# A change to a kernel

A Trainium2 kernel in raw Bass. Each change is traced through the code before it is run; then its result is given, and at the end why.

## The inputs

The reference program's inputs, by name, type and shape:

~~~text
x: float32 [64, 256, 512]
ctx_768: float32 [64, 256, 384]
L0_xattn_W_text: float32 [512, 512]
L0_xattn_b_text: float32 [512]
L0_xattn_W_audio: float32 [384, 512]
L0_xattn_b_audio: float32 [512]
L0_xattn_W_out: float32 [512, 512]
L0_xattn_b_out: float32 [512]
L0_xattn_g1: float32 [512]
L0_xattn_beta1: float32 [512]
L0_xattn_g2: float32 [512]
L0_xattn_beta2: float32 [512]
L0_xattn_g_out: float32 [512]
L0_xattn_beta_out: float32 [512]
~~~

## The kernel

This version passes the check below. Parts that the changes do not touch are left out, as marked.

~~~python
from contextlib import ExitStack
import numpy as np
import concourse.bass as bass
from concourse import mybir
F32 = mybir.dt.float32
F32R = mybir.dt.float32r
ALU = mybir.AluOpType
ACT = mybir.ActivationFunctionType
AX_X = mybir.AxisListType.X
P = 128
EPS = 1e-5
def cross_attention_kernel(nc, x_rows, xT, c_rows, cT, w_text, b_text, w_audio, b_audio, w_out, b_out,
                           g1, beta1, g2, beta2, g_out, beta_out, out):
    N, T, D = x_rows.shape[0], x_rows.shape[2], x_rows.shape[3]
    DC = c_rows.shape[3]
    H = w_text.shape[1]
    NB = 2
    LT = ST = T // NB
    L = S = LT * P
    DT, CT, HT = D // P, DC // P, H // P
    assert D == H == 4 * P and LT == ST == 2 and T == HT == DT and NB * L == 512 and N >= 6 and N % 2 == 0
    SCALE = float(1.0 / np.sqrt(np.float32(H)))
    with ExitStack() as stack:
        def sb(name, shape, dt=F32):
            return stack.enter_context(nc.sbuf_tensor(name, shape, dt))
        def bank(name):
            return stack.enter_context(nc.psum_tensor(name, [P, 512], F32))
        def sem(name):
            return stack.enter_context(nc.semaphore(name))
        ident = sb("ident", [P, P])
        neg_half, neg_one = sb("neg_half", [P, T]), sb("neg_one", [P, 1])
# ... lines 32 to 41 left out
        g1_col, beta1_col = sb("g1_col", [P, HT]), sb("beta1_col", [P, HT])
        g2_col, beta2_col = sb("g2_col", [P, HT]), sb("beta2_col", [P, HT])
        xT_in, cT_in = sb("xT_in", [P, DT, T * P]), sb("cT_in", [P, CT, T * P])
        c_kept = sb("c_kept", [P, T, DC])
        c_hi, c_lo = sb("c_hi", [P, T, DC], F32R), sb("c_lo", [P, T, DC], F32R)
        y_rows = [sb(f"y_rows{n}", [P, T, H]) for n in range(2)]
        xT_hi, xT_lo = sb("xT_hi", [P, DT, T * P], F32R), sb("xT_lo", [P, DT, T * P], F32R)
# ... lines 49 to 53 left out
        probs = sb("probs", [P, T, S])
        pT_hi, pT_lo = sb("pT_hi", [P, NB, ST * L], F32R), sb("pT_lo", [P, NB, ST * L], F32R)
        pcT_hi, pcT_lo = sb("pcT_hi", [P, CT, T * P], F32R), sb("pcT_lo", [P, CT, T * P], F32R)
        k_ssq, q_ssq = sb("k_ssq", [P, T]), sb("q_ssq", [P, T])
        k_ve, q_ve = sb("k_ve", [P, T]), sb("q_ve", [P, T])
        k_rs, q_rs = sb("k_rs", [P, T]), sb("q_rs", [P, T])
        y_bn, y_mv = sb("y_bn", [P, T, 6]), sb("y_mv", [P, T, 2])
        y_sc = sb("y_sc", [P, T, 3])
        row_max, neg_max = sb("row_max", [P, T]), sb("neg_max", [P, T])
        row_sum, row_inv = sb("row_sum", [P, T]), sb("row_inv", [P, T])
        wide = [bank(f"wide{t}") for t in range(T)]
        turn = [bank(f"turn{n}") for n in range(2)]
        score = [bank(f"score{b}") for b in range(NB)]
        wa_stage, wt_stage, wo_stage, waT_stage = k_cols, q_cols, y_rows[1], y_rows[0]
        wa_loaded, wo_loaded, wt_loaded = sem("wa_loaded"), sem("wo_loaded"), sem("wt_loaded")
        columns_loaded, rows_loaded = sem("columns_loaded"), sem("rows_loaded")
        x_loaded, c_loaded = sem("x_loaded"), sem("c_loaded")
        xT_loaded, cT_loaded = sem("xT_loaded"), sem("cT_loaded")
        stored = [sem(f"stored{t}") for t in range(T)]
        passed = sem("passed")
# ... lines 74 to 77 left out
        wt_hi_made, wt_split = sem("wt_hi_made"), sem("wt_split")
# ... lines 79 to 81 left out
        wao_done, wao_hi_made, wao_split = sem("wao_done"), sem("wao_hi_made"), sem("wao_split")
        bao_done, bao_made = sem("bao_done"), sem("bao_made")
        k_done, q_done, out_done = sem("k_done"), sem("q_done"), sem("out_done")
        k_sum_turned, q_sum_turned, pT_done = sem("k_sum_turned"), sem("q_sum_turned"), sem("pT_done")
        k_rs_spread, q_rs_spread = sem("k_rs_spread"), sem("q_rs_spread")
        score_done, pc_done = sem("score_done"), sem("pc_done")
        xT_hi_made, cT_hi_made = sem("xT_hi_made"), sem("cT_hi_made")
        k_centred, k_squared = sem("k_centred"), sem("k_squared")
        q_centred, q_squared, y_normed = sem("q_centred"), sem("q_squared"), sem("y_normed")
        kT_hi_made, qT_hi_made = sem("kT_hi_made"), sem("qT_hi_made")
        probs_made, pT_hi_made, pc_hi_made = sem("probs_made"), sem("pT_hi_made"), sem("pc_hi_made")
        xT_split, cT_split, pT_split, pc_split = sem("xT_split"), sem("cT_split"), sem("pT_split"), sem("pc_split")
        k_added, k_summed, k_ssq_made = sem("k_added"), sem("k_summed"), sem("k_ssq_made")
        q_added, q_summed, q_ssq_made = sem("q_added"), sem("q_summed"), sem("q_ssq_made")
        k_normed, q_normed = sem("k_normed"), sem("q_normed")
        kT_split, qT_split = sem("kT_split"), sem("qT_split")
        y_summed, y_stats, y_moments = sem("y_summed"), sem("y_stats"), sem("y_moments")
        max_made, neg_max_made, sums_inverted = sem("max_made"), sem("neg_max_made"), sem("sums_inverted")
        k_paired, q_paired = sem("k_paired"), sem("q_paired")
        k_var, q_var, y_var = sem("k_var"), sem("q_var"), sem("y_var")
        k_rstd, q_rstd, y_rstd = sem("k_rstd"), sem("q_rstd"), sem("y_rstd")
        y_scales = sem("y_scales")
        c_hi_made, c_split, x_biased = sem("c_hi_made"), sem("c_split"), sem("x_biased")
# ... lines 105 to 107 left out
        def wait(eng, semaphore, value):
            if not isinstance(value, int) or value > 0:
                eng.wait_ge(semaphore, value)
        def wait_apart(eng, semaphore, value):
            if not isinstance(value, int) or value > 0:
                eng.wait_ge(semaphore, value)
                eng.sem_inc(passed, 1)
# ... lines 115 to 124 left out
        def _(sp):
            def load_cT(i):
                sp.dma_start(cT_in[:], cT[i]).then_inc(cT_loaded, 16)
            def load_xT(i):
                sp.dma_start(xT_in[:], xT[i]).then_inc(xT_loaded, 16)
            def load_c(i):
                sp.dma_start(c_kept[:], c_rows[i]).then_inc(c_loaded, 16)
            def load_x(i, odd, t):
                sp.dma_start(y_rows[odd][:, t, :], x_rows[i, :, t, :]).then_inc(x_loaded, 16)
            sp.dma_start(wa_stage[:, 0:CT, :], w_audio.rearrange("(t p) h -> p t h", p=P)).then_inc(wa_loaded, 16)
            load_cT(0)
            columns = [(ba_col, b_audio), (bt_col, b_text), (g1_col, g1), (beta1_col, beta1),
# ... lines 137 to 146 left out
            def store_y(j, odd, t):
                wait_apart(sp, y_ready, T * j + t + 1)
                sp.dma_start(out[j, :, t, :], y_rows[odd][:, t, :]).then_inc(stored[t], 16)
            def step(i, odd, first=False, last=False):
                if not isinstance(i, int) or i >= 2:
                    store_y(i - 2, odd, 2)
                    store_y(i - 2, odd, 3)
                if not first:
                    wait_apart(sp, c_split, T * i)
                load_c(i)
                if not last:
                    wait_apart(sp, cT_split, CT * (i + 1))
                    load_cT(i + 1)
                if first:
                    wait_apart(sp, xT_split, DT)
                    load_xT(1)
                    sp.wait_ge(wao_done, CT)
                elif isinstance(i, int) and i == 1:
                    sp.wait_ge(bao_done, 1)
                for t in range(T):
                    if not isinstance(i, int) or i >= 2:
                        wait_apart(sp, stored[t], 16 * (i - 1))
                    load_x(i, odd, t)
                if not first and not last:
                    wait_apart(sp, xT_split, DT * (i + 1))
                    load_xT(i + 1)
                if not first:
                    store_y(i - 1, 1 - odd, 0)
                    store_y(i - 1, 1 - odd, 1)
            run_steps(sp, step)
            store_y(N - 2, 0, 2)
            store_y(N - 2, 0, 3)
            for t, by, count in ((0, 1, 1), (2, 1, 2), (1, 0, 1), (3, 1, 3)):
                sp.wait_ge(last_ready[by], count)
                sp.dma_start(out[N - 1, :, t, :], y_rows[1][:, t, :]).then_inc(stored[t], 16)
            for t in range(T):
                sp.wait_ge(stored[t], 16 * N)
        @block.tensor
        def _(pe):
# ... lines 186 to 194 left out
            def transposes(to, blocks):
                for m, b in enumerate(blocks):
                    done = nc.tensor.transpose(to[:, m * P:(m + 1) * P], b, ident[:])
                return done
# ... lines 199 to 205 left out
            def project_q(i, h):
                pe.wait_ge(k_centred, HT * i + h + 1)
                cols = slice(h * P, (h + 1) * P)
                terms = [(wt_hi[:, d, cols], wt_lo[:, d, cols], xT_hi[:, d, :], xT_lo[:, d, :]) for d in range(DT)]
                product(wide[h][:], terms, xT_split if h == 0 else None, DT * i).then_inc(q_done, 1)
            def turn_sum(i, to, summed, turned):
                pe.wait_ge(summed, i + 1)
                transposes(to, [square_sum[:, t * P:(t + 1) * P] for t in range(T)]).then_inc(turned, 1)
            def spread_rs(i, to, rs, rstd, spread):
                pe.wait_ge(rstd, i + 1)
                transposes(to, [rs[:, t:t + 1].broadcast_to([P, P]) for t in range(T)]).then_inc(spread, 1)
            def turn_p(j, b):
                pe.wait_ge(probs_made, T * j + LT * (b + 1))
                transposes(turn[b], [probs[:, LT * b + l, s * P:(s + 1) * P] for s in range(ST) for l in range(LT)]
                           ).then_inc(pT_done, 1)
            def scores(i, b, l):
                at = LT * b + l
# ... lines 223 to 250 left out
            def output(j, t):
                for d in range(CT):
                    output_part(j, t, d)
# ... lines 254 to 275 left out
            pe.wait_ge(wa_split, CT)
            def step(i, odd, first=False, last=False):
                j = i - 1
                project_k(i, 0)
                if not first:
                    turn_p(j, 0)
                project_k(i, 1)
                if not first:
                    turn_p(j, 1)
                project_k(i, 2)
                project_k(i, 3)
                if first:
                    pe.wait_ge(wt_split, DT)
                project_q(i, 0)
                if not first:
                    pe.wait_ge(pT_split, NB * j + 1)
                turn_sum(i, turn[0], k_summed, k_sum_turned)
                project_q(i, 1)
                spread_rs(i, turn[0], k_rs, k_rstd, k_rs_spread)
                project_q(i, 2)
                project_q(i, 3)
                if first:
                    fold_weights(0)
                else:
# ... lines 300 to 332 left out
            pe.wait_ge(q_centred, HT * N)
            output(N - 2, T - 1)
            turn_p(N - 1, 1)
            for b in range(NB):
                for d in range(CT):
                    if b == 0 and d == 2:
                        pe.wait_ge(pT_split, NB * (N - 1) + 1)
                    probs_context(N - 1, d, range(b, b + 1))
            for t in range(T):
                output(N - 1, t)
        @block.scalar
        def _(act):
            def xT_high(i, d):
                act.wait_ge(xT_loaded, 16 * (i + 1))
                wait(act, q_done, T * i)
                nc.scalar.copy(xT_hi[:, d, :], xT_in[:, d, :]).then_inc(xT_hi_made, 1)
            def cT_high(i, d):
                act.wait_ge(cT_loaded, 16 * (i + 1))
                wait(act, k_done, T * i)
                nc.scalar.copy(cT_hi[:, d, :], cT_in[:, d, :]).then_inc(cT_hi_made, 1)
            def pT_high(j, b):
                act.wait_ge(pT_done, NB * j + b + 1)
                wait(act, pc_done, CT * j)
                nc.scalar.copy(pT_hi[:, b, :], turn[b][:]).then_inc(pT_hi_made, 1)
            def pc_high(j, d):
                act.wait_ge(pc_done, CT * j + d + 1)
                wait(act, out_done, T * j)
                of = (score[0], score[1], turn[0])[d]
                nc.scalar.copy(pcT_hi[:, d, :], of[:]).then_inc(pc_hi_made, 1)
# ... lines 362 to 365 left out
            def k_centre(i, h):
                wait(act, kT_split, HT * (i - 1) + h + 1)
                wait(act, q_summed, i)
                centre(k_cols, h, bac_col, k_done, i, k_centred, k_squared)
            def q_centre(i, h):
                wait(act, qT_split, HT * (i - 1) + h + 1)
                act.wait_ge(k_summed, i + 1)
                centre(q_cols, h, btc_col, q_done, i, q_centred, q_squared)
            def k_high(i, h):
                act.wait_ge(k_normed, HT * i + h + 1)
                nc.scalar.activation(kT_hi[:, h, :], k_cols[:, h, :], ACT.Identity,
                                     bias=beta2_col[:, h:h + 1]).then_inc(kT_hi_made, 1)
            def q_high(i, h):
                act.wait_ge(q_normed, HT * i + h + 1)
                nc.scalar.activation(qT_hi[:, h, :], q_cols[:, h, :], ACT.Identity,
                                     bias=beta1_col[:, h:h + 1]).then_inc(qT_hi_made, 1)
            def y_norm(j, odd, t):
                act.wait_ge(y_scales, T * j + t + 1)
                nc.scalar.activation(y_rows[odd][:, t, :], y_rows[odd][:, t, :], ACT.Identity,
                                     scale=y_sc[:, t, 0:1], bias=y_sc[:, t, 1:2]).then_inc(y_normed, 1)
            def exponentials(i, b):
# ... lines 387 to 389 left out
                for l in range(LT):
                    at = LT * b + l
                    nc.scalar.activation(probs[:, at, :], score[b][:, l * S:(l + 1) * S], ACT.Exp,
                                         scale=SCALE, bias=neg_max[:, at:at + 1],
                                         accum_out=row_sum[:, at:at + 1]).then_inc(probs_made, 1)
            def wao_high(d):
                act.wait_ge(wao_done, d + 1)
                nc.scalar.copy(wao_hi[:, d, :], wide[d][:]).then_inc(wao_hi_made, 1)
# ... lines 398 to 411 left out
            waT_copy(3)
            act.wait_ge(wa_split, CT)
            act.wait_ge(b_centred, 2)
            def step(i, odd, first=False, last=False):
                j = i - 1
                if not first:
                    pT_high(j, 0)
                k_centre(i, 0)
                if not isinstance(i, int) or i >= 2:
                    y_norm(i - 2, odd, 2)
                if not first:
                    pT_high(j, 1)
                xT_high(i, 0)
                k_centre(i, 1)
                k_centre(i, 2)
                xT_high(i, 1)
                xT_high(i, 2)
                if not isinstance(i, int) or i >= 2:
                    y_norm(i - 2, odd, 3)
                xT_high(i, 3)
                k_centre(i, 3)
                if first:
                    act.wait_ge(wt_split, DT)
                q_centre(i, 0)
                q_centre(i, 1)
                k_high(i, 0)
                k_high(i, 1)
                q_centre(i, 2)
                k_high(i, 2)
                k_high(i, 3)
                q_centre(i, 3)
                if first:
                    wao_high(0)
                    wao_high(1)
                else:
                    for d in range(CT):
                        pc_high(j, d)
                for h in range(HT):
                    q_high(i, h)
                if first:
                    wao_high(2)
                if not last:
                    cT_high(i + 1, 0)
                    cT_high(i + 1, 1)
                    cT_high(i + 1, 2)
                if not first:
                    y_norm(j, 1 - odd, 0)
                exponentials(i, 0)
                if not first:
                    y_norm(j, 1 - odd, 1)
                exponentials(i, 1)
            run_steps(act, step)
            for b in range(NB):
                pT_high(N - 1, b)
            y_norm(N - 2, 0, 2)
            for d in range(CT):
                pc_high(N - 1, d)
            y_norm(N - 2, 0, 3)
# ... lines 470 to 472 left out
        def _(dve):
            def low(to, whole, hi):
                return nc.vector.tensor_tensor(to, whole, hi.bitcast(F32), ALU.subtract)
            def xT_low(i, d):
                dve.wait_ge(xT_hi_made, DT * i + d + 1)
                low(xT_lo[:, d, :], xT_in[:, d, :], xT_hi[:, d, :]).then_inc(xT_split, 1)
            def cT_low(i, d):
                dve.wait_ge(cT_hi_made, CT * i + d + 1)
                low(cT_lo[:, d, :], cT_in[:, d, :], cT_hi[:, d, :]).then_inc(cT_split, 1)
            def pT_low(j, b):
                dve.wait_ge(pT_hi_made, NB * j + b + 1)
                low(pT_lo[:, b, :], turn[b][:], pT_hi[:, b, :]).then_inc(pT_split, 1)
            def pc_low(j, d):
                dve.wait_ge(pc_hi_made, CT * j + d + 1)
                of = (score[0], score[1], turn[0])[d]
                low(pcT_lo[:, d, :], of[:], pcT_hi[:, d, :]).then_inc(pc_split, 1)
            def add_square(i, paired, squared, added):
                dve.wait_ge(paired, i + 1)
                dve.wait_ge(squared, HT * i + 3)
                nc.vector.tensor_tensor(squares[:, 2, :], squares[:, 0, :], squares[:, 2, :],
                                        ALU.add).then_inc(added, 1)
            def sum_squares(i, squared, added, summed, sum_turned, before):
                wait(dve, sum_turned, before)
                dve.wait_ge(added, i + 1)
                dve.wait_ge(squared, HT * (i + 1))
                nc.vector.tensor_tensor(square_sum[:], squares[:, 2, :], squares[:, 3, :],
                                        ALU.add).then_inc(summed, 1)
            def sum_rows(i, of, turned, ssq, made):
                dve.wait_ge(turned, i + 1)
                nc.vector.reduce_sum(ssq[:], of[:].rearrange("p (t f) -> p t f", t=T), AX_X).then_inc(made, 1)
# ... lines 503 to 513 left out
            def k_norm(i, h):
                norm(i, h, turn[0], k_cols, g2_col, k_centred, k_rs_spread, k_normed)
            def q_norm(i, h):
                norm(i, h, turn[1], q_cols, g1_col, q_centred, q_rs_spread, q_normed)
            def k_low(i, h):
                shifted_low(i, h, kT_lo, kT_hi, k_cols, beta2_col, kT_hi_made, kT_split)
# ... lines 520 to 528 left out
            def y_stat(j, odd, t):
                dve.wait_ge(y_summed, T * j + t + 1)
                nc.vector.bn_stats(y_bn[:, t, :], y_rows[odd][:, t, :]).then_inc(y_stats, 1)
            def y_moment(j, t):
                wait_apart(dve, y_stats, T * j + t + 1)
                nc.vector.bn_aggr(y_mv[:, t, :], y_bn[:, t, :]).then_inc(y_moments, 1)
            def maxima(i, b):
                tiles = slice(LT * b, LT * (b + 1))
                dve.wait_ge(score_done, NB * i + b + 1)
                nc.vector.reduce_max(row_max[:, tiles], score[b][:].rearrange("p (l s) -> p l s", l=LT),
                                     AX_X).then_inc(max_made, 1)
                dve.wait_ge(max_made, NB * i + b + 1)
                nc.vector.tensor_scalar(neg_max[:, tiles], row_max[:, tiles], -SCALE, None,
                                        ALU.mult).then_inc(neg_max_made, 1)
            def invert_sums(j):
                dve.wait_ge(probs_made, T * (j + 1))
                nc.vector.reciprocal(row_inv[:], row_sum[:]).then_inc(sums_inverted, 1)
            def finish_last(t):
                rows = y_rows[1][:, t, :]
                dve.wait_ge(y_normed, T * (N - 1) + t + 1)
                nc.vector.tensor_tensor(rows, rows, go_row[:], ALU.mult).then_inc(last_scaled[1], 1)
                dve.wait_ge(last_scaled[1], max(t, 1))
                nc.vector.tensor_tensor(rows, rows, betao_row[:], ALU.add).then_inc(last_ready[1], 1)
# ... lines 552 to 578 left out
            dve.wait_ge(b_mean_made, 1)
            for n, (to, of) in enumerate(((bac_col, ba_col), (btc_col, bt_col))):
                nc.vector.tensor_scalar(to[:], of[:], b_mean[:, n:n + 1], None, ALU.add).then_inc(b_centred, 1)
            dve.wait_ge(wt_loaded, 16)
            weights_means(wt_stage, DT, wt_mean, wt_summed, wt_mean_made)
            def step(i, odd, first=False, last=False):
                j = i - 1
                if not first:
                    invert_sums(j)
                    pT_low(j, 0)
                    pT_low(j, 1)
                xT_low(i, 0)
                if first:
                    for d in range(DT):
                        weights_low(wt_lo, wt_hi, wt_stage, d, wt_mean, wt_hi_made, wt_split)
                xT_low(i, 1)
                xT_low(i, 2)
                add_square(i, k_paired, k_squared, k_added)
                xT_low(i, 3)
                sum_squares(i, k_squared, k_added, k_summed, q_sum_turned, i)
                sum_rows(i, turn[0], k_sum_turned, k_ssq, k_ssq_made)
                k_norm(i, 0)
                k_norm(i, 1)
                k_low(i, 0)
                k_norm(i, 2)
                k_norm(i, 3)
                k_low(i, 1)
                add_square(i, q_paired, q_squared, q_added)
                k_low(i, 2)
                sum_squares(i, q_squared, q_added, q_summed, k_sum_turned, i + 1)
                k_low(i, 3)
                if not first:
                    pc_low(j, 0)
                sum_rows(i, turn[1], q_sum_turned, q_ssq, q_ssq_made)
                if not first:
                    pc_low(j, 1)
                    pc_low(j, 2)
# ... lines 616 to 631 left out
                    y_sum(j, 1 - odd, 1)
                if not last:
                    cT_low(i + 1, 0)
                if not first:
                    y_stat(j, 1 - odd, 0)
                    y_stat(j, 1 - odd, 1)
                    y_moment(j, 0)
                if not last:
                    cT_low(i + 1, 1)
                if not first:
                    y_moment(j, 1)
                    y_sum(j, 1 - odd, 2)
                    if not last:
                        y_sum(j, 1 - odd, 3)
                if not last:
                    cT_low(i + 1, 2)
                maxima(i, 0)
                maxima(i, 1)
                if not first:
                    y_stat(j, 1 - odd, 2)
                    if not last:
                        y_stat(j, 1 - odd, 3)
                    y_moment(j, 2)
                    if not last:
                        y_moment(j, 3)
            run_steps(dve, step)
# ... lines 658 to 673 left out
                finish_last(t)
        @block.gpsimd
        def _(pool):
            def scales(i, t, moments, mv, sc, var, rstd, made):
                at = T * i + t + 1
                wait_apart(pool, moments, at)
                nc.gpsimd.tensor_scalar(sc[:, t, 2:3], mv[:, t, 1:2], EPS, 1.0, ALU.add, ALU.mult).then_inc(var, 1)
                pool.wait_ge(var, at)
                nc.gpsimd.tensor_tensor(sc[:, t, 0:1], sc[:, t, 2:3], neg_half[:, 0:1], ALU.pow).then_inc(rstd, 1)
                wait_apart(pool, rstd, at)
                nc.gpsimd.tensor_scalar(sc[:, t, 1:2], mv[:, t, 0:1], sc[:, t, 0:1], neg_one[:, 0:1],
                                        ALU.mult, ALU.mult).then_inc(made, 1)
            def pair_squares(i, squared, paired):
                pool.wait_ge(squared, HT * i + 2)
                nc.gpsimd.tensor_tensor(squares[:, 0, :], squares[:, 0, :], squares[:, 1, :],
                                        ALU.add).then_inc(paired, 1)
            def row_rstd(i, ssq_made, ssq, ve, rs, var, rstd):
                wait_apart(pool, ssq_made, i + 1)
                nc.gpsimd.tensor_scalar(ve[:], ssq[:], 1.0 / H, EPS, ALU.mult, ALU.add).then_inc(var, 1)
                pool.wait_ge(var, i + 1)
                nc.gpsimd.tensor_tensor(rs[:], ve[:], neg_half[:], ALU.pow).then_inc(rstd, 1)
            def y_scale(j, t):
                scales(j, t, y_moments, y_mv, y_sc, y_var, y_rstd, y_scales)
            def split_c(i, t):
                if t == 0:
                    wait_apart(pool, c_loaded, 16 * (i + 1))
                    wait_apart(pool, pc_done, CT * i)
                nc.gpsimd.tensor_scalar(c_hi[:, t, :], c_kept[:, t, :], 1.0, 1.0, ALU.mult,
                                        ALU.mult).then_inc(c_hi_made, 1)
                pool.wait_ge(c_hi_made, T * i + t + 1)
                nc.gpsimd.tensor_tensor(c_lo[:, t, :], c_kept[:, t, :], c_hi[:, t, :].bitcast(F32),
                                        ALU.subtract).then_inc(c_split, 1)
            def bias_x(i, odd):
                wait_apart(pool, x_loaded, 16 * T * (i + 1))
                wait_apart(pool, x_biased, 16 * i)
                nc.gpsimd.dma_start(y_rows[odd][:], bao_row[:].rearrange("p (o h) -> p o h", o=1).broadcast_to([P, T, H]),
                                    accum_op=ALU.add).then_inc(x_biased, 16)
# ... lines 711 to 726 left out
            nc.gpsimd.affine_select(out=ident[:], in_=ident[:], compare_op=ALU.not_equal, fill=1.0, base=0,
                                    pattern=[[-1, P]], channel_multiplier=1).then_inc(ident_made, 1)
            nc.gpsimd.memset(ones[:], 1.0).then_inc(ident_made, 1)
            pool.wait_ge(wt_mean_made, 1)
            for d in range(DT):
                nc.gpsimd.tensor_scalar(wt_hi[:, d, :], wt_stage[:, d, :], wt_mean[:, d:d + 1], 1.0, ALU.add,
                                        ALU.mult).then_inc(wt_hi_made, 1)
            def step(i, odd, first=False, last=False):
                j = i - 1
                pair_squares(i, k_squared, k_paired)
                if not isinstance(i, int) or i >= 2:
                    finish_y(i - 2, odd, 2)
                    finish_y(i - 2, odd, 3)
                row_rstd(i, k_ssq_made, k_ssq, k_ve, k_rs, k_var, k_rstd)
                if not first:
                    bias_x(i, odd)
                pair_squares(i, q_squared, q_paired)
                row_rstd(i, q_ssq_made, q_ssq, q_ve, q_rs, q_var, q_rstd)
                if first:
                    pool.wait_ge(bao_made, 1)
                    pool.wait_ge(wao_done, CT)
                    bias_x(i, odd)
                for t in range(T):
                    split_c(i, t)
                if not first:
                    y_scale(j, 0)
                    y_scale(j, 1)
                    finish_y(j, 1 - odd, 0)
                    y_scale(j, 2)
                    y_scale(j, 3)
                    finish_y(j, 1 - odd, 1)
            run_steps(pool, step)
            for t in (2, 3):
                finish_y(N - 2, 0, t)
            for t in range(T):
                y_scale(N - 1, t)
            finish_last(1)
_INS = ["L0_xattn_W_text", "L0_xattn_b_text", "L0_xattn_W_audio", "L0_xattn_b_audio",
        "L0_xattn_W_out", "L0_xattn_b_out", "L0_xattn_g1", "L0_xattn_beta1", "L0_xattn_g2", "L0_xattn_beta2",
        "L0_xattn_g_out", "L0_xattn_beta_out"]
def kernel(**inputs):
# ... lines 768 to 773 left out
    B, L, D = x.shape
    DC = ctx.shape[2]
    N, TOK = B // 2, 2 * L
    T = TOK // P
# ... lines 778 to 784 left out
    for name, of in laid_out + [(name, inputs[name]) for name in _INS]:
        a = _np.ascontiguousarray(of)
        arrays[f"in_{name}"] = a
        args.append(nc.dram_tensor(f"in_{name}", a.shape, _mybir.dt.from_np(a.dtype), kind="ExternalInput").ap())
    out = nc.dram_tensor("out", arrays["in_x_rows"].shape, _mybir.dt.float32, kind="ExternalOutput").ap()
# ... lines 790 to 794 left out
~~~

## The check

Each version is built for the chip and then run in the instruction-level simulator with its race detector on. The run must end, and the outputs must be finite and agree with the reference within bounds. A version can fail by a data race, a semaphore race, a deadlock, NaN or inf, wrong values, a read of memory that it has not written, or a refusal by the build. The simulator fills memory that was never written with NaN and refuses most reads of bytes that still belong to an earlier tile.

## Change 1, to the kernel above

~~~diff
--- before.py
+++ after.py
@@ -59,7 +59,7 @@
         k_rs, q_rs = sb("k_rs", [P, T]), sb("q_rs", [P, T])
         y_bn, y_mv = sb("y_bn", [P, T, 6]), sb("y_mv", [P, T, 2])
         y_sc = sb("y_sc", [P, T, 3])
-        row_max, neg_max = sb("row_max", [P, T]), sb("neg_max", [P, T])
+        neg_max = sb("neg_max", [P, T])
         row_sum, row_inv = sb("row_sum", [P, T]), sb("row_inv", [P, T])
         wide = [bank(f"wide{t}") for t in range(T)]
         turn = [bank(f"turn{n}") for n in range(2)]
@@ -86,6 +86,7 @@
         k_rs_spread, q_rs_spread = sem("k_rs_spread"), sem("q_rs_spread")
         score_done, pc_done = sem("score_done"), sem("pc_done")
         xT_hi_made, cT_hi_made = sem("xT_hi_made"), sem("cT_hi_made")
+        xT_negated = sem("xT_negated")
         k_centred, k_squared = sem("k_centred"), sem("k_squared")
         q_centred, q_squared, y_normed = sem("q_centred"), sem("q_squared"), sem("y_normed")
         kT_hi_made, qT_hi_made = sem("kT_hi_made"), sem("qT_hi_made")
@@ -96,7 +97,7 @@
         k_normed, q_normed = sem("k_normed"), sem("q_normed")
         kT_split, qT_split = sem("kT_split"), sem("qT_split")
         y_summed, y_stats, y_moments = sem("y_summed"), sem("y_stats"), sem("y_moments")
-        max_made, neg_max_made, sums_inverted = sem("max_made"), sem("neg_max_made"), sem("sums_inverted")
+        q_scaled, neg_max_made, sums_inverted = sem("q_scaled"), sem("neg_max_made"), sem("sums_inverted")
         k_paired, q_paired = sem("k_paired"), sem("q_paired")
         k_var, q_var, y_var = sem("k_var"), sem("q_var"), sem("y_var")
         k_rstd, q_rstd, y_rstd = sem("k_rstd"), sem("q_rstd"), sem("y_rstd")
@@ -147,35 +148,30 @@
             def store_y(j, odd, t):
                 wait_apart(sp, y_ready, T * j + t + 1)
                 sp.dma_start(out[j, :, t, :], y_rows[odd][:, t, :]).then_inc(stored[t], 16)
+            load_c(0)
             def step(i, odd, first=False, last=False):
-                if not isinstance(i, int) or i >= 2:
-                    store_y(i - 2, odd, 2)
-                    store_y(i - 2, odd, 3)
-                if not first:
-                    wait_apart(sp, c_split, T * i)
-                load_c(i)
                 if not last:
                     wait_apart(sp, cT_split, CT * (i + 1))
                     load_cT(i + 1)
-                if first:
-                    wait_apart(sp, xT_split, DT)
-                    load_xT(1)
+                    wait_apart(sp, xT_split, 16 * (i + 1))
+                    load_xT(i + 1)
+                if first:
                     sp.wait_ge(wao_done, CT)
                 elif isinstance(i, int) and i == 1:
                     sp.wait_ge(bao_done, 1)
+                else:
+                    for t in range(T):
+                        store_y(i - 2, odd, t)
                 for t in range(T):
                     if not isinstance(i, int) or i >= 2:
                         wait_apart(sp, stored[t], 16 * (i - 1))
                     load_x(i, odd, t)
-                if not first and not last:
-                    wait_apart(sp, xT_split, DT * (i + 1))
-                    load_xT(i + 1)
-                if not first:
-                    store_y(i - 1, 1 - odd, 0)
-                    store_y(i - 1, 1 - odd, 1)
+                if not last:
+                    wait_apart(sp, c_split, T * (i + 1))
+                    load_c(i + 1)
             run_steps(sp, step)
-            store_y(N - 2, 0, 2)
-            store_y(N - 2, 0, 3)
+            for t in range(T):
+                store_y(N - 2, 0, t)
             for t, by, count in ((0, 1, 1), (2, 1, 2), (1, 0, 1), (3, 1, 3)):
                 sp.wait_ge(last_ready[by], count)
                 sp.dma_start(out[N - 1, :, t, :], y_rows[1][:, t, :]).then_inc(stored[t], 16)
@@ -207,7 +203,9 @@
                 pe.wait_ge(k_centred, HT * i + h + 1)
                 cols = slice(h * P, (h + 1) * P)
                 terms = [(wt_hi[:, d, cols], wt_lo[:, d, cols], xT_hi[:, d, :], xT_lo[:, d, :]) for d in range(DT)]
-                product(wide[h][:], terms, xT_split if h == 0 else None, DT * i).then_inc(q_done, 1)
+                if h == 0:
+                    pe.wait_ge(xT_split, 16 * (i + 1))
+                product(wide[h][:], terms).then_inc(q_done, 1)
             def turn_sum(i, to, summed, turned):
                 pe.wait_ge(summed, i + 1)
                 transposes(to, [square_sum[:, t * P:(t + 1) * P] for t in range(T)]).then_inc(turned, 1)
@@ -216,7 +214,7 @@
                 transposes(to, [rs[:, t:t + 1].broadcast_to([P, P]) for t in range(T)]).then_inc(spread, 1)
             def turn_p(j, b):
                 pe.wait_ge(probs_made, T * j + LT * (b + 1))
-                transposes(turn[b], [probs[:, LT * b + l, s * P:(s + 1) * P] for s in range(ST) for l in range(LT)]
+                transposes(score[b], [probs[:, LT * b + l, s * P:(s + 1) * P] for s in range(ST) for l in range(LT)]
                            ).then_inc(pT_done, 1)
             def scores(i, b, l):
                 at = LT * b + l
@@ -276,23 +274,19 @@
             pe.wait_ge(wa_split, CT)
             def step(i, odd, first=False, last=False):
                 j = i - 1
-                project_k(i, 0)
-                if not first:
-                    turn_p(j, 0)
-                project_k(i, 1)
-                if not first:
-                    turn_p(j, 1)
-                project_k(i, 2)
-                project_k(i, 3)
+                for h in range(HT):
+                    project_k(i, h)
                 if first:
                     pe.wait_ge(wt_split, DT)
                 project_q(i, 0)
-                if not first:
-                    pe.wait_ge(pT_split, NB * j + 1)
                 turn_sum(i, turn[0], k_summed, k_sum_turned)
                 project_q(i, 1)
                 spread_rs(i, turn[0], k_rs, k_rstd, k_rs_spread)
+                if not first:
+                    turn_p(j, 0)
                 project_q(i, 2)
+                if not first:
+                    turn_p(j, 1)
                 project_q(i, 3)
                 if first:
                     fold_weights(0)
@@ -342,10 +336,17 @@
                 output(N - 1, t)
         @block.scalar
         def _(act):
-            def xT_high(i, d):
+            def xT_high(i):
                 act.wait_ge(xT_loaded, 16 * (i + 1))
                 wait(act, q_done, T * i)
-                nc.scalar.copy(xT_hi[:, d, :], xT_in[:, d, :]).then_inc(xT_hi_made, 1)
+                nc.scalar.copy(xT_hi[:], xT_in[:]).then_inc(xT_hi_made, 1)
+            def xT_minus(i):
+                act.wait_ge(xT_hi_made, i + 1)
+                nc.scalar.mul(xT_lo[:], xT_hi[:].bitcast(F32), -1.0).then_inc(xT_negated, 1)
+            def c_high(i):
+                act.wait_ge(c_loaded, 16 * (i + 1))
+                wait(act, pc_done, CT * i)
+                nc.scalar.copy(c_hi[:], c_kept[:]).then_inc(c_hi_made, 1)
             def cT_high(i, d):
                 act.wait_ge(cT_loaded, 16 * (i + 1))
                 wait(act, k_done, T * i)
@@ -353,7 +354,7 @@
             def pT_high(j, b):
                 act.wait_ge(pT_done, NB * j + b + 1)
                 wait(act, pc_done, CT * j)
-                nc.scalar.copy(pT_hi[:, b, :], turn[b][:]).then_inc(pT_hi_made, 1)
+                nc.scalar.copy(pT_hi[:, b, :], score[b][:]).then_inc(pT_hi_made, 1)
             def pc_high(j, d):
                 act.wait_ge(pc_done, CT * j + d + 1)
                 wait(act, out_done, T * j)
@@ -390,7 +391,7 @@
                 for l in range(LT):
                     at = LT * b + l
                     nc.scalar.activation(probs[:, at, :], score[b][:, l * S:(l + 1) * S], ACT.Exp,
-                                         scale=SCALE, bias=neg_max[:, at:at + 1],
+                                         bias=neg_max[:, at:at + 1],
                                          accum_out=row_sum[:, at:at + 1]).then_inc(probs_made, 1)
             def wao_high(d):
                 act.wait_ge(wao_done, d + 1)
@@ -412,32 +413,31 @@
             waT_copy(3)
             act.wait_ge(wa_split, CT)
             act.wait_ge(b_centred, 2)
+            act.wait_ge(q_scaled, 2)
             def step(i, odd, first=False, last=False):
                 j = i - 1
-                if not first:
-                    pT_high(j, 0)
+                late = not isinstance(i, int) or i >= 2
+                if first:
+                    xT_high(0)
+                    xT_minus(0)
                 k_centre(i, 0)
-                if not isinstance(i, int) or i >= 2:
-                    y_norm(i - 2, odd, 2)
-                if not first:
-                    pT_high(j, 1)
-                xT_high(i, 0)
+                if not first:
+                    exponentials(j, 1)
                 k_centre(i, 1)
                 k_centre(i, 2)
-                xT_high(i, 1)
-                xT_high(i, 2)
-                if not isinstance(i, int) or i >= 2:
-                    y_norm(i - 2, odd, 3)
-                xT_high(i, 3)
                 k_centre(i, 3)
-                if first:
-                    act.wait_ge(wt_split, DT)
                 q_centre(i, 0)
+                if late:
+                    y_norm(i - 2, odd, 0)
                 q_centre(i, 1)
+                if not first:
+                    pT_high(j, 0)
                 k_high(i, 0)
                 k_high(i, 1)
+                k_high(i, 2)
+                if not first:
+                    pT_high(j, 1)
                 q_centre(i, 2)
-                k_high(i, 2)
                 k_high(i, 3)
                 q_centre(i, 3)
                 if first:
@@ -446,23 +446,34 @@
                 else:
                     for d in range(CT):
                         pc_high(j, d)
-                for h in range(HT):
-                    q_high(i, h)
+                if late:
+                    y_norm(i - 2, odd, 1)
+                if not last:
+                    xT_high(i + 1)
+                q_high(i, 0)
+                q_high(i, 1)
+                if not last:
+                    xT_minus(i + 1)
+                q_high(i, 2)
+                q_high(i, 3)
                 if first:
                     wao_high(2)
+                c_high(i)
+                if late:
+                    y_norm(i - 2, odd, 2)
                 if not last:
                     cT_high(i + 1, 0)
                     cT_high(i + 1, 1)
                     cT_high(i + 1, 2)
-                if not first:
-                    y_norm(j, 1 - odd, 0)
+                if late:
+                    y_norm(i - 2, odd, 3)
                 exponentials(i, 0)
-                if not first:
-                    y_norm(j, 1 - odd, 1)
-                exponentials(i, 1)
             run_steps(act, step)
+            exponentials(N - 1, 1)
             for b in range(NB):
                 pT_high(N - 1, b)
+            y_norm(N - 2, 0, 0)
+            y_norm(N - 2, 0, 1)
             y_norm(N - 2, 0, 2)
             for d in range(CT):
                 pc_high(N - 1, d)
@@ -473,15 +484,12 @@
         def _(dve):
             def low(to, whole, hi):
                 return nc.vector.tensor_tensor(to, whole, hi.bitcast(F32), ALU.subtract)
-            def xT_low(i, d):
-                dve.wait_ge(xT_hi_made, DT * i + d + 1)
-                low(xT_lo[:, d, :], xT_in[:, d, :], xT_hi[:, d, :]).then_inc(xT_split, 1)
             def cT_low(i, d):
                 dve.wait_ge(cT_hi_made, CT * i + d + 1)
                 low(cT_lo[:, d, :], cT_in[:, d, :], cT_hi[:, d, :]).then_inc(cT_split, 1)
             def pT_low(j, b):
                 dve.wait_ge(pT_hi_made, NB * j + b + 1)
-                low(pT_lo[:, b, :], turn[b][:], pT_hi[:, b, :]).then_inc(pT_split, 1)
+                low(pT_lo[:, b, :], score[b][:], pT_hi[:, b, :]).then_inc(pT_split, 1)
             def pc_low(j, d):
                 dve.wait_ge(pc_hi_made, CT * j + d + 1)
                 of = (score[0], score[1], turn[0])[d]
@@ -535,11 +543,8 @@
             def maxima(i, b):
                 tiles = slice(LT * b, LT * (b + 1))
                 dve.wait_ge(score_done, NB * i + b + 1)
-                nc.vector.reduce_max(row_max[:, tiles], score[b][:].rearrange("p (l s) -> p l s", l=LT),
-                                     AX_X).then_inc(max_made, 1)
-                dve.wait_ge(max_made, NB * i + b + 1)
-                nc.vector.tensor_scalar(neg_max[:, tiles], row_max[:, tiles], -SCALE, None,
-                                        ALU.mult).then_inc(neg_max_made, 1)
+                nc.vector.reduce_max(neg_max[:, tiles], score[b][:].rearrange("p (l s) -> p l s", l=LT),
+                                     AX_X, negate=True).then_inc(neg_max_made, 1)
             def invert_sums(j):
                 dve.wait_ge(probs_made, T * (j + 1))
                 nc.vector.reciprocal(row_inv[:], row_sum[:]).then_inc(sums_inverted, 1)
@@ -579,36 +584,36 @@
             dve.wait_ge(b_mean_made, 1)
             for n, (to, of) in enumerate(((bac_col, ba_col), (btc_col, bt_col))):
                 nc.vector.tensor_scalar(to[:], of[:], b_mean[:, n:n + 1], None, ALU.add).then_inc(b_centred, 1)
+            for of in (g1_col, beta1_col):
+                nc.vector.tensor_scalar(of[:], of[:], SCALE, None, ALU.mult).then_inc(q_scaled, 1)
             dve.wait_ge(wt_loaded, 16)
             weights_means(wt_stage, DT, wt_mean, wt_summed, wt_mean_made)
             def step(i, odd, first=False, last=False):
                 j = i - 1
-                if not first:
-                    invert_sums(j)
-                    pT_low(j, 0)
-                    pT_low(j, 1)
-                xT_low(i, 0)
                 if first:
                     for d in range(DT):
                         weights_low(wt_lo, wt_hi, wt_stage, d, wt_mean, wt_hi_made, wt_split)
-                xT_low(i, 1)
-                xT_low(i, 2)
+                if not first:
+                    invert_sums(j)
                 add_square(i, k_paired, k_squared, k_added)
-                xT_low(i, 3)
                 sum_squares(i, k_squared, k_added, k_summed, q_sum_turned, i)
                 sum_rows(i, turn[0], k_sum_turned, k_ssq, k_ssq_made)
                 k_norm(i, 0)
                 k_norm(i, 1)
+                if not first:
+                    pT_low(j, 0)
+                k_norm(i, 2)
                 k_low(i, 0)
-                k_norm(i, 2)
                 k_norm(i, 3)
+                if not first:
+                    pT_low(j, 1)
                 k_low(i, 1)
+                k_low(i, 2)
                 add_square(i, q_paired, q_squared, q_added)
-                k_low(i, 2)
                 sum_squares(i, q_squared, q_added, q_summed, k_sum_turned, i + 1)
+                if not first:
+                    pc_low(j, 0)
                 k_low(i, 3)
-                if not first:
-                    pc_low(j, 0)
                 sum_rows(i, turn[1], q_sum_turned, q_ssq, q_ssq_made)
                 if not first:
                     pc_low(j, 1)
@@ -632,25 +637,23 @@
                     y_sum(j, 1 - odd, 1)
                 if not last:
                     cT_low(i + 1, 0)
+                    cT_low(i + 1, 1)
+                maxima(i, 0)
+                if not last:
+                    cT_low(i + 1, 2)
+                if not first:
+                    y_sum(j, 1 - odd, 2)
+                maxima(i, 1)
+                if not first and not last:
+                    y_sum(j, 1 - odd, 3)
                 if not first:
                     y_stat(j, 1 - odd, 0)
                     y_stat(j, 1 - odd, 1)
-                    y_moment(j, 0)
-                if not last:
-                    cT_low(i + 1, 1)
-                if not first:
-                    y_moment(j, 1)
-                    y_sum(j, 1 - odd, 2)
-                    if not last:
-                        y_sum(j, 1 - odd, 3)
-                if not last:
-                    cT_low(i + 1, 2)
-                maxima(i, 0)
-                maxima(i, 1)
-                if not first:
                     y_stat(j, 1 - odd, 2)
                     if not last:
                         y_stat(j, 1 - odd, 3)
+                    y_moment(j, 0)
+                    y_moment(j, 1)
                     y_moment(j, 2)
                     if not last:
                         y_moment(j, 3)
@@ -674,15 +677,19 @@
                 finish_last(t)
         @block.gpsimd
         def _(pool):
-            def scales(i, t, moments, mv, sc, var, rstd, made):
-                at = T * i + t + 1
-                wait_apart(pool, moments, at)
-                nc.gpsimd.tensor_scalar(sc[:, t, 2:3], mv[:, t, 1:2], EPS, 1.0, ALU.add, ALU.mult).then_inc(var, 1)
-                pool.wait_ge(var, at)
-                nc.gpsimd.tensor_tensor(sc[:, t, 0:1], sc[:, t, 2:3], neg_half[:, 0:1], ALU.pow).then_inc(rstd, 1)
-                wait_apart(pool, rstd, at)
-                nc.gpsimd.tensor_scalar(sc[:, t, 1:2], mv[:, t, 0:1], sc[:, t, 0:1], neg_one[:, 0:1],
-                                        ALU.mult, ALU.mult).then_inc(made, 1)
+            def scales(j, t):
+                at = T * j + t + 2
+                both = slice(t, t + 2)
+                wait_apart(pool, y_moments, at)
+                nc.gpsimd.tensor_scalar(y_sc[:, both, 2:3], y_mv[:, both, 1:2], EPS, 1.0, ALU.add,
+                                        ALU.mult).then_inc(y_var, 2)
+                pool.wait_ge(y_var, at)
+                nc.gpsimd.tensor_tensor(y_sc[:, both, 0:1], y_sc[:, both, 2:3], neg_half[:, 0:2].rearrange("p (t o) -> p t o", o=1),
+                                        ALU.pow).then_inc(y_rstd, 2)
+                wait_apart(pool, y_rstd, at)
+                for n in (t, t + 1):
+                    nc.gpsimd.tensor_scalar(y_sc[:, n, 1:2], y_mv[:, n, 0:1], y_sc[:, n, 0:1], neg_one[:, 0:1],
+                                            ALU.mult, ALU.mult).then_inc(y_scales, 1)
             def pair_squares(i, squared, paired):
                 pool.wait_ge(squared, HT * i + 2)
                 nc.gpsimd.tensor_tensor(squares[:, 0, :], squares[:, 0, :], squares[:, 1, :],
@@ -692,15 +699,12 @@
                 nc.gpsimd.tensor_scalar(ve[:], ssq[:], 1.0 / H, EPS, ALU.mult, ALU.add).then_inc(var, 1)
                 pool.wait_ge(var, i + 1)
                 nc.gpsimd.tensor_tensor(rs[:], ve[:], neg_half[:], ALU.pow).then_inc(rstd, 1)
-            def y_scale(j, t):
-                scales(j, t, y_moments, y_mv, y_sc, y_var, y_rstd, y_scales)
+            def add_xT(i):
+                wait_apart(pool, xT_negated, i + 1)
+                nc.gpsimd.dma_start(xT_lo[:], xT_in[:], accum_op=ALU.add).then_inc(xT_split, 16)
             def split_c(i, t):
                 if t == 0:
-                    wait_apart(pool, c_loaded, 16 * (i + 1))
-                    wait_apart(pool, pc_done, CT * i)
-                nc.gpsimd.tensor_scalar(c_hi[:, t, :], c_kept[:, t, :], 1.0, 1.0, ALU.mult,
-                                        ALU.mult).then_inc(c_hi_made, 1)
-                pool.wait_ge(c_hi_made, T * i + t + 1)
+                    pool.wait_ge(c_hi_made, i + 1)
                 nc.gpsimd.tensor_tensor(c_lo[:, t, :], c_kept[:, t, :], c_hi[:, t, :].bitcast(F32),
                                         ALU.subtract).then_inc(c_split, 1)
             def bias_x(i, odd):
@@ -727,39 +731,45 @@
             nc.gpsimd.affine_select(out=ident[:], in_=ident[:], compare_op=ALU.not_equal, fill=1.0, base=0,
                                     pattern=[[-1, P]], channel_multiplier=1).then_inc(ident_made, 1)
             nc.gpsimd.memset(ones[:], 1.0).then_inc(ident_made, 1)
+            add_xT(0)
             pool.wait_ge(wt_mean_made, 1)
             for d in range(DT):
                 nc.gpsimd.tensor_scalar(wt_hi[:, d, :], wt_stage[:, d, :], wt_mean[:, d:d + 1], 1.0, ALU.add,
                                         ALU.mult).then_inc(wt_hi_made, 1)
             def step(i, odd, first=False, last=False):
                 j = i - 1
+                late = not isinstance(i, int) or i >= 2
                 pair_squares(i, k_squared, k_paired)
-                if not isinstance(i, int) or i >= 2:
+                if late:
+                    scales(i - 2, 0)
+                row_rstd(i, k_ssq_made, k_ssq, k_ve, k_rs, k_var, k_rstd)
+                if late:
+                    scales(i - 2, 2)
+                pair_squares(i, q_squared, q_paired)
+                if not first:
+                    bias_x(j, 1 - odd)
+                if late:
+                    finish_y(i - 2, odd, 0)
+                row_rstd(i, q_ssq_made, q_ssq, q_ve, q_rs, q_var, q_rstd)
+                if late:
+                    finish_y(i - 2, odd, 1)
+                if not last:
+                    add_xT(i + 1)
+                for t in range(T):
+                    split_c(i, t)
+                if late:
                     finish_y(i - 2, odd, 2)
                     finish_y(i - 2, odd, 3)
-                row_rstd(i, k_ssq_made, k_ssq, k_ve, k_rs, k_var, k_rstd)
-                if not first:
-                    bias_x(i, odd)
-                pair_squares(i, q_squared, q_paired)
-                row_rstd(i, q_ssq_made, q_ssq, q_ve, q_rs, q_var, q_rstd)
                 if first:
                     pool.wait_ge(bao_made, 1)
-                    pool.wait_ge(wao_done, CT)
-                    bias_x(i, odd)
-                for t in range(T):
-                    split_c(i, t)
-                if not first:
-                    y_scale(j, 0)
-                    y_scale(j, 1)
-                    finish_y(j, 1 - odd, 0)
-                    y_scale(j, 2)
-                    y_scale(j, 3)
-                    finish_y(j, 1 - odd, 1)
             run_steps(pool, step)
-            for t in (2, 3):
+            scales(N - 2, 0)
+            scales(N - 2, 2)
+            for t in range(T):
                 finish_y(N - 2, 0, t)
-            for t in range(T):
-                y_scale(N - 1, t)
+            bias_x(N - 1, 1)
+            scales(N - 1, 0)
+            scales(N - 1, 2)
             finish_last(1)
 _INS = ["L0_xattn_W_text", "L0_xattn_b_text", "L0_xattn_W_audio", "L0_xattn_b_audio",
         "L0_xattn_W_out", "L0_xattn_b_out", "L0_xattn_g1", "L0_xattn_beta1", "L0_xattn_g2", "L0_xattn_beta2",
~~~

### Trace

1. The hunks in order.
   - `row_max` is dropped. `xT_negated` is new, and `q_scaled` replaces `max_made`.
   - SP: `load_c(0)` is hoisted, the loads are reordered, and all four `store_y(i-2)` precede `load_x(i)`. `xT_split` now counts in 16s.
   - PE: `project_q` waits once on `xT_split`. `turn_p` writes `score[b]` instead of `turn[b]` and moves later. A wait on `pT_split` goes.
   - ACT: whole-tile `xT_high`, new `xT_minus` and `c_high`. `pT_high` reads `score[b]`, the Exp loses its scale, `exponentials(j, 1)` moves into the next step, and a wait on `wt_split` goes.
   - DVE: `xT_low` goes. `pT_low` reads `score[b]`, `maxima` uses a negated reduce, `g1_col` and `beta1_col` are scaled, and the step is reordered.
   - Pool: paired `scales`, an accumulating DMA `add_xT`, `split_c` without its high part, and `bias_x` and `finish_y` one step later.

2. Scale arithmetic. Do `g1_col` and `beta1_col` reach their readers scaled? Both are multiplied by `SCALE`, and ACT waits `q_scaled` 2 before its first step. `q_norm` waits on `q_centred`, which ACT raises afterwards, so the DVE's own read is ordered through ACT. Scores come out scaled, `neg_max` is the negated maximum of the same scores, and Exp takes no scale. Consistent.

3. The removed `act.wait_ge(wt_split, DT)`. `wt_stage` is `q_cols`, which `q_centre(0, h)` writes while `weights_low` could still read it. PE keeps `pe.wait_ge(wt_split, DT)` before `project_q(0, 0)`, and `q_centre` is passed `q_done`. The body of `centre` is left out, but its input is that product, so `q_done` carries the order.

4. xT. `xT_high(i)` waits `q_done >= T*i`, so neither `xT_hi` nor `xT_lo` is rewritten under PE. `xT_minus(i)` waits `xT_hi_made >= i+1`. `add_xT(i)` waits `xT_negated >= i+1` and adds `xT_in`, leaving x minus its high part. For i=0, 1, N-1 the target of `xT_split` is 16, 32, 16N. SP reloads `xT_in` only after 16*(i+1). The DMA is issued from Pool, as the Trainium skill requires for an accumulate or for a cast into float32r. It does not say more about both together. The accumulating DMA has no second writer, since the negation completed first.

5. c. `c_high(i)` waits `c_loaded` 16*(i+1) and `pc_done` CT*i. `split_c` waits `c_hi_made >= i+1` (1, 2, N), one increment per step. `load_c(i+1)` waits `c_split` T*(i+1), which follows the reads of both engines. Closed.

6. Cycles. SP step i needs `cT_split` CT*(i+1) and `xT_split` 16*(i+1), both produced by step i-1 work. It then needs `y_ready` from `finish_y(i-2)`, in Pool step i. Pool step i needs x of j=i-1, loaded in SP step i-1, and c of i, loaded at the end of SP step i-1. ACT's `y_norm(i-2, odd, 0)` needs `scales(i-2, 0)`, which Pool runs right after the first pairing. `xT_minus(i+1)` comes after `q_high(i, 1)`, whose statistics Pool produces before `add_xT(i+1)`. No cycle appears in a middle step.

7. `scales`. `y_var` and `y_rstd` rise by 2 against targets T*j+2 and T*j+4; `y_scales` rises by one twice. The operands are [P,2,1] on SBUF. In the tail, `scales(N-2, 2)` needs `y_moment(N-2, 3)`, and `y_norm(N-2, 0, 2)` precedes `pc_high(N-1, d)` on ACT. The DVE tail that makes that moment is left out, so whether it sits before `pc_low(N-1)` cannot be read here.

8. `score[b]` as home of the transposes, middle step. Could `turn_p(j, b)` overwrite scores still in use? It waits `probs_made` T*j+LT*(b+1), hence after the Exps, which follow the maxima through `neg_max_made`. `exponentials(j, 1)` runs in ACT step i before PE needs it. `probs` is rewritten only after `pT_high`, which waited `pT_done`. These close. The context product for d=0 and d=1 then lands in the same banks, because `pc_high` reads `of = (score[0], score[1], turn[0])[d]`. With both b in one call, d=1 follows a d=0 product that consumes both transposes.

9. The tail, whose PE lines are unchanged:
   `turn_p(N - 1, 1)`, then `for b in range(NB): for d in range(CT):`, with `if b == 0 and d == 2: pe.wait_ge(pT_split, NB * (N - 1) + 1)` and `probs_context(N - 1, d, range(b, b + 1))`.
   Formerly `turn_p(N-1, 1)` filled `turn[1]`, which no context product touches. The only overlap was d=2 on `turn[0]`, and the printed wait guards exactly that.
   Now `turn_p(N-1, 1)` fills all 512 columns of `score[1]`. The next trips are b=0 d=0 into `score[0]`, then b=0 d=1 into `score[1]`.

10. Is b=0 d=1 held until `pT_high(N-1, 1)` and `pT_low(N-1, 1)` have read `score[1]`? That needs `pT_split >= NB*N`, which is 2N. The printed wait comes at d=2 and asks only 2(N-1)+1, covering b=0. The data needed by b=0 is `pT_hi[:, 0, :]` and `pT_lo[:, 0, :]`, the first half only. The body of `probs_context` is left out; a wait there for the b=1 half would empty the b=0-first loop of its purpose. ACT does `pT_high(N-1, 0)` and then `pT_high(N-1, 1)`, and DVE its lows behind them, so PE can begin d=1 as soon as half 0 is split.

11. The result is a PE write into `score[1]` beside an ACT and a DVE read of it, with nothing printed ordering them. The Trainium skill says two engines on one bank and quadrant at once collide even at different columns, and the b=0 columns are part of what is still to be read. The old wait for `turn[0]` no longer guards anything that holds transposes.

12. Weighing. The middle steps, the xT DMA and the c path close. The first fault met is the PE tail: the move of the transposes into the score banks was not carried into the last loop, whose b=0, d=1 product overwrites the second half's transposes. The unseen DVE tail (step 7) is a lesser deadlock risk, and the accumulating DMA into float32r a lesser build risk. The forecast is a data race on `score[1]` in the last drain.

Verdict before the run: it fails with a data race (chance of passing: 14 in 100).

### Result

The version failed with a semaphore race.

~~~text
SemaphoreRace: Pool (I-3717) waits for semaphore $105 x_loaded >= 64, which can be met by SP (I-74) (incremented it to 16), SP (I-75) (incremented it to 32), SP (I-76) (incremented it to 48), SP (I-77) (incremented it to 64) and also by SP (I-88) (incremented it to 80), SP (I-89) (incremented it to 96), SP (I-90) (incremented it to 112), SP (I-91) (incremented it to 128): on hardware the wait may pass after either.
~~~

## Trying a fix

Pool's wait on `x_loaded` for 64 is `bias_x(0)`: 16 * T * 1. SP I-74 to I-77, reaching 16 to 64, are the four `load_x(0)`; I-88 to I-91, reaching 80 to 128, are the four `load_x(1)`. The change moved `bias_x(0)` into Pool step 1, behind `split_c(0, t)`, so the `c_split` wait no longer orders `load_x(1)` after it. `cT_split`, `xT_split` and `bao_done` do not either. From i = 2, `store_y(i - 2, odd, t)` needs `finish_y`, which follows `bias_x(i - 1)`; only step 1 lacks this link. The later increments must follow Pool's wait or the counted increments. An SP wait for `x_loaded` 16 * T in the step 1 branch supplies the second order and leaves `bias_x` in its new place.

~~~diff
--- before.py
+++ after.py
@@ -160,4 +160,5 @@
                 elif isinstance(i, int) and i == 1:
                     sp.wait_ge(bao_done, 1)
+                    sp.wait_ge(x_loaded, 16 * T)
                 else:
                     for t in range(T):
~~~

SP issues no `load_x(1)` until all four `load_x(0)` have raised `x_loaded` to 64, so 80 to 128 come after the counted increments. Those loads were already issued, so the wait adds no cycle. The main risk is hidden behind this fault: the PE tail may write `score[1]` for b = 0, d = 1 before ACT and DVE have read the last transposes. The left-out body of `probs_context` decides that, so failure remains somewhat more likely. Chance of passing: 42 in 100.

The patched version failed with a data race.

~~~text
PsumBankConflict: PSUM bank conflict (core 0): PE WRITE(score1) and the earlier Activation READ(score1) both use PSUM bank 7, partitions 0-31, and nothing orders them: the earlier instruction is Activation instruction #1375 and engine PE is only synchronized with Activation instructions through #1374. Two engines may not access one 2048-byte PSUM bank within the same 32-partition quadrant at the same time, reads included and whether or not their bytes overlap (here partitions 0-127 on Activation and 0-127 on PE): the bank is one single-ported RAM per partition and the hardware does not arbitrate. On trn2 the NEFF runs to completion and NRT reports TRAINIUM_NC_ERROR_TYPE_PSUM_COLLISION (NRT_EXEC_COMPLETED_WITH_ERR, code 1004), a colliding read can return corrupted data and a colliding Activation or DVE write is mostly dropped; measured for every pairing of a PE write, an Activation read or write and a DVE read or write in one block, clean across quadrants and across banks. Order the two with a semaphore wait, or put them on different banks. (neuron-cc's scheduler fences such pairs, in
~~~

### A second try, on top of the first

The first fault is gone; the run now shows one it hid, which step 10 foresaw. PE writes `score[1]`, bank 7, while ACT #1375 still reads it, and PE is ordered only through ACT #1374. These are very likely `pT_high(N - 1, 1)` and `pT_high(N - 1, 0)`, adjacent in the ACT tail. The change put the second half's transposes into `score[1]`, but the PE tail kept its wait at d == 2 for 2(N-1)+1, the guard of the old `turn[0]`. The product for b = 0, d = 1 goes to `score[1]` first. It needs `pT_split` at NB * N, 2N, which `pT_low(N - 1, 1)` gives after its own read and behind ACT's. Moving the wait to d == 1 with that count covers both readers; d == 2 follows in PE order.

~~~diff
--- before.py
+++ after.py
@@ -331,6 +331,6 @@
             for b in range(NB):
                 for d in range(CT):
-                    if b == 0 and d == 2:
-                        pe.wait_ge(pT_split, NB * (N - 1) + 1)
+                    if b == 0 and d == 1:
+                        pe.wait_ge(pT_split, NB * N)
                     probs_context(N - 1, d, range(b, b + 1))
             for t in range(T):
~~~

`pT_split` reaches 2N only after ACT has made `pT_hi` and DVE has read `score[1]` for the last half, so the product can no longer overwrite live transposes. Both halves were turned before the loop and ACT's `pT_high` precedes its last `pc_high`, so a cycle is unlikely, though the DVE tail is left out. The b = 0, d = 0 product on `score[0]` relies on waits inside `probs_context`. Further hidden faults in the output tail keep some doubt. Chance of passing: 80 in 100.

The patched version passed the check.

The run confirms that the two waits together pass the simulator's check; the patched version was not run on a chip. The `pT_split` wait was tested only with the `x_loaded` wait in place. The first try rests on the left-out body of `finish_y` for the order from i = 2, and the second on that of `probs_context` for the product on `score[0]`; the run reports no fault at either place. The message gives ACT #1374 and #1375 by number only, but the second patch changes nothing but the PE tail, which bears out their reading as the last two `pT_high`. Both cure their faults by adding an order the program lacked. SP gives up overlapping `load_x(1)` with `load_x(0)`, and PE gives up starting its b = 0, d = 1 and d = 2 products beside the second half's split. The rest of the change stays.

## Why change 1 failed

For a wait for at least a count, a later increment is safe when it is ordered after that wait, or after the increments that the wait counted. Before the change the first held: Pool ran `bias_x(0)` before `split_c(0)`, whose `c_split` SP awaited before `load_c(1)`. The patch supplies the second. On a chip the accumulate could meet rows that have not landed.

The second fault has its own rule, from the Trainium skill's page on PSUM: two engines on one bank and quadrant must be ordered, reads included. Before the change `turn[1]` kept those transposes out of every context product's bank.

The trace in hindsight. The first miss is in step 6, which took "Pool step i needs x of j=i-1, loaded in SP step i-1" only as a test for cycles. It assumed that a wait which can be met is met by its own loads. No step recounted `16 * T * (i + 1)` against the loads SP may already have issued, although step 1 recorded `bias_x` as one step later. Listing SP's waits before `load_x(1)` beside Pool's order in steps 0 and 1 would have shown the gap.

Steps 9 to 11 hold: the second run reported the hazard on `score[1]`, and the target of 2N in step 10 is the one the patched version waits for. Step 12 is wrong in calling this the first fault met, since the `x_loaded` wait in the opening steps failed before it. Its claim that the middle steps close also fails at step 1, where nothing ordered `load_x(1)` after Pool's wait or after the loads that the wait counts.

Step 1 is inexact on `finish_y`: only tiles 0 and 1 moved a step later, while tiles 2 and 3 stay in step j+2.

To carry over. When a change moves a wait for at least a count, or moves increments of its semaphore, check what still orders the increments it does not count after that wait, or after the increments it counts; if nothing does, its count can be filled by the wrong ones.
